# Half-slot x loads and stores, double-buffered statistics with a reordered vector schedule, weight signs moved to the vector engine, and tensor-engine warm-up matmuls

A Trainium2 kernel in raw Bass, reviewed for correctness before it was run.

## The reference

~~~python
import numpy as np
import jax
import jax.numpy as jnp
def _softmax(x, axis=-1):
    return jax.nn.softmax(x, axis=axis)
def _gelu(x):
    return jax.nn.gelu(x, approximate=True)
def _silu(x):
    return jax.nn.silu(x)
def _sigmoid(x):
    return jax.nn.sigmoid(x)
def _layernorm(x, axis=-1, eps=1e-05):
    m = jnp.mean(x, axis=axis, keepdims=True)
    v = jnp.var(x, axis=axis, keepdims=True)
    return (x - m) / jnp.sqrt(v + eps)
def _scatter_add(tgt, idx, src, axis=0):
    return tgt.at[idx].add(src)
def _segment_sum(src, seg, n):
    return jax.ops.segment_sum(src, seg, n)
kernel_name = 'mk_conv_preact_d1_conv_nchw256_r4_00f009'
def setup_inputs(seed: int=0):
    np.random.seed(seed)
    _w = jnp.asarray
    def _rec_inputs():
        import jax
        import jax.numpy as jnp
        _gk = jax.random.key(seed)
        x = -0.0002091 + 1 * jax.random.normal(jax.random.fold_in(_gk, 1), (32, 64, 56, 56), jnp.float32)
        return x
    x = _rec_inputs()
    def _L0_conv_setup():
        import jax, jax.numpy as jnp
        import numpy as np
        BOUND = 1.0
        key = jax.random.key(seed)
        kx, kw = jax.random.split(key)
        x = jax.random.normal(kx, (32, 64, 56, 56), dtype=jnp.float32)
        fan_in = 64 * 3 * 3
        fan_out = 64 * 3 * 3
        std = 2.0 * np.sqrt(2.0 / (fan_in + fan_out))
        W = jax.random.normal(kw, (64, 64, 3, 3), dtype=jnp.float32) * std
        return {'x': x, 'W': W}
    _L0_conv_all = _L0_conv_setup()
    _L0_conv_in = {k: v for k, v in _L0_conv_all.items() if k in ('W',)}
    del _L0_conv_all
    return {'x': x, 'L0_conv_W': _L0_conv_in['W']}
def reference(x, L0_conv_W):
    import jax
    import jax.numpy as jnp
    def _L0_conv_ref(x, W):
        import jax, jax.numpy as jnp
        import numpy as np
        BOUND = 1.0
        cw = jnp.clip(W, -BOUND, BOUND)
        bw = cw + jax.lax.stop_gradient(jnp.sign(W) - cw)
        out = jax.lax.conv_general_dilated(x, bw, window_strides=(1, 1), padding=((1, 1), (1, 1)), dimension_numbers=('NCHW', 'OIHW', 'NCHW'))
        return out
    def _gn(v, G=32, eps=1e-05):
        B_, C_, H_, W_ = v.shape
        g = v.reshape(B_, G, C_ // G, H_, W_)
        m = jnp.mean(g, axis=(2, 3, 4), keepdims=True)
        s = jnp.var(g, axis=(2, 3, 4), keepdims=True)
        return ((g - m) / jnp.sqrt(s + eps)).reshape(v.shape)
    def _ln_c(v, eps=1e-06):
        m = jnp.mean(v, axis=1, keepdims=True)
        s = jnp.var(v, axis=1, keepdims=True)
        return (v - m) / jnp.sqrt(s + eps)
    def _ln_t(v, eps=1e-05):
        m = jnp.mean(v, axis=-1, keepdims=True)
        s = jnp.var(v, axis=-1, keepdims=True)
        return (v - m) / jnp.sqrt(s + eps)
    def _to_tokens(v):
        B_, C_, H_, W_ = v.shape
        return v.reshape(B_, C_, H_ * W_).transpose(0, 2, 1)
    def _from_tokens(t, like):
        B_, C_, H_, W_ = like.shape
        return t.transpose(0, 2, 1).reshape(B_, C_, H_, W_)
    x = x + _L0_conv_ref(_gn(x), L0_conv_W)
    return x
_drawn_inputs = setup_inputs
def setup_inputs(seed=0):
    import zlib
    import numpy as np
    out = dict(_drawn_inputs(seed))
    spreads = {}
    factors = {}
    for name, (base, spread) in spreads.items():
        noise = np.random.default_rng([zlib.crc32(name.encode()), seed]).standard_normal(out[name].shape)
        drawn = base * np.exp(spread * noise) if base else spread * noise
        out[name] = jnp.asarray(drawn.astype(out[name].dtype))
    for name, factor in factors.items():
        out[name] = (out[name] * factor).astype(out[name].dtype)
    return out
~~~

## The kernel before

This version passed the check below.

~~~python
from contextlib import ExitStack
import concourse.bass as bass
from concourse import mybir
F32 = mybir.dt.float32
F16 = mybir.dt.float16
ALU = mybir.AluOpType
ACT = mybir.ActivationFunctionType
GROUPS = 32
EPS = 1e-5
SCALE = 2.0 ** 9
XRING = 4
TRING = 2
NRING = 2
def conv_preact_kernel(nc: bass.Bass, x: bass.AP, w: bass.AP, out: bass.AP):
    B, C, H, W = x.shape
    CO, _, KH, KW = w.shape
    assert 2 * C == 128 and CO == C and C // GROUPS == 2 and KH == KW == 3
    assert (C // GROUPS) * H * W * SCALE ** 2 < 65504.0 ** 2
    PAIRS = B // 2
    HW = H * W
    LEAD = 2
    PW = LEAD + W
    PHW = (H + 1) * PW
    BR = 8
    BN = BR * W
    NB = H // BR
    TAPS = KH * KW
    GR = [range(0, 2), range(2, 4), range(4, 6), range(6, 7)]
    NG = len(GR)
    assert BN <= 512 and H % BR == 0 and GR[-1][-1] == NB - 1
    assert PAIRS % XRING == 0 and PAIRS > XRING and XRING % TRING == 0 and TRING == NRING
    FIRST = [(0, 9), (9, 25), (25, 41), (41, 56)]
    REST = [(0, 28), (28, 56)]
    NF, NR = len(FIRST), len(REST)
    PIECE = 14
    def chunks(first):
        return FIRST if first else REST
    def chunks_done(pair, c):
        return (pair - 1) * NR + NF + c + 1
    def chunk_of_row(row, first):
        return next(c for c, (a, b) in enumerate(chunks(first)) if a <= row < b)
    x_pairs = x.rearrange("(n b) c h w -> n (b c) (h w)", b=2)
    out_pairs = out.rearrange("(n b) c h w -> n (b c) (h w)", b=2)
    with ExitStack() as ctx:
        def sb(name, shape, dt):
            return ctx.enter_context(nc.sbuf_tensor(name, shape, dt))
        def sem(name):
            return ctx.enter_context(nc.semaphore(name))
        xbuf = sb("xbuf", [128, XRING, HW], F32)
        xnorm = sb("xnorm", [128, NRING, HW], F32)
        halves = sb("halves", [128, TRING, 2, PHW], F16)
        w_raw = sb("w_raw", [CO, C * TAPS], F32)
        w_pos = sb("w_pos", [CO, C * TAPS], F32)
        w_neg = sb("w_neg", [CO, C * TAPS], F32)
        w_sign = sb("w_sign", [CO, TAPS, 2, C], F16)
        w_taps = sb("w_taps", [128, TAPS, CO], F16)
        ident = sb("ident", [CO, CO], F16)
        stats = sb("stats", [128, NB, 6], F32)
        own = sb("own", [128, 2], F32)
        other = sb("other", [128, 2], F32)
        half_mean, neg_mean, apart, within, square, var, std, inv, ratio, factor = [
            sb(name, [128, 1], F32) for name in
            ("half_mean", "neg_mean", "apart", "within", "square", "var", "std", "inv", "ratio", "factor")]
        coef = sb("coef", [128, XRING, 2], F32)
        zero = sb("zero", [128, 1], F32)
        warm = sb("warm", [128, 1], F32)
        psum = ctx.enter_context(nc.psum_tensor("psum", [128, 8, 512], F32))
        x0_loaded = [sem(f"x0_loaded{g}") for g in range(NG)]
        loaded = [sem(f"loaded{s}") for s in range(XRING)]
        stored = [sem(f"stored{s}") for s in range(XRING)]
        w_loaded = sem("w_loaded")
        w_step = sem("w_step")
        ident_step = sem("ident_step")
        zero_ready = sem("zero_ready")
        borders_ready = sem("borders_ready")
        w_turned = sem("w_turned")
        w_ready = sem("w_ready")
        blocks_ready = sem("blocks_ready")
        coef_step = sem("coef_step")
        var_ready = sem("var_ready")
        std_ready = sem("std_ready")
        coef_ready = sem("coef_ready")
        xnorm_ready = sem("xnorm_ready")
        hi_ready = sem("hi_ready")
        hi_a_ready = sem("hi_a_ready")
        lo_a_ready = sem("lo_a_ready")
        lo_b_ready = sem("lo_b_ready")
        conv_done = sem("conv_done")
        evacuated = sem("evacuated")
        def rows(t, a, b):
            return t[:, a * W:b * W].rearrange("p (h w) -> p h w", w=W)
        def inner(img, slot, lanes, a, b):
            v = halves[lanes, slot, img, :].rearrange("p (h w) -> p h w", w=PW)
            return v[:, a:b, LEAD:LEAD + W]
        LOW, HIGH, ALL = slice(0, 64), slice(64, 128), slice(0, 128)
        def loads_done(it, s):
            return 16 * (it + 1) if s else 16 * it
        block = ctx.enter_context(nc.Block())
        @block.sync
        def _(sp):
            for g, blocks in enumerate(GR):
                part = slice(blocks[0] * BN, (blocks[-1] + 1) * BN)
                sp.dma_start(xbuf[:, 0, part], x_pairs[0][:, part]).then_inc(x0_loaded[g], 16)
            for s in range(1, XRING):
                sp.dma_start(xbuf[:, s, :], x_pairs[s]).then_inc(loaded[s], 16)
            def store(it, s, parts):
                for groups in parts:
                    sp.wait_ge(evacuated, (it * XRING + s) * NG + groups[-1] + 1)
                    part = slice(GR[groups[0]][0] * BN, (GR[groups[-1]][-1] + 1) * BN)
                    sp.dma_start(out_pairs[it * XRING + s][:, part],
                                 xbuf[:, s, part]).then_inc(stored[s], 16)
            with sp.Fori(0, PAIRS // XRING - 1) as it:
                for s in range(XRING):
                    store(it, s, [range(0, 2), range(2, NG)])
                    sp.wait_ge(stored[s], (it + 1) * 32)
                    sp.dma_start(xbuf[:, s, :], x_pairs[(it + 1) * XRING + s]).then_inc(loaded[s], 16)
            last = PAIRS // XRING - 1
            for s in range(XRING):
                store(last, s, [range(g, g + 1) for g in range(NG)] if s == XRING - 1
                      else [range(0, 2), range(2, NG)])
            for s in range(XRING):
                n = NG if s == XRING - 1 else 2
                sp.wait_ge(stored[s], last * 32 + n * 16)
        @block.gpsimd
        def _(pool):
            nc.gpsimd.memset(ident[:], 0.0).then_inc(ident_step, 1)
            pool.wait_ge(ident_step, 1)
            nc.gpsimd.affine_select(out=ident[:], in_=ident[:], compare_op=ALU.not_equal, fill=1.0,
                                    base=0, pattern=[[-1, CO]], channel_multiplier=1).then_inc(ident_step, 1)
            fronts = halves[:].rearrange("p t i (h w) -> p (t i) h w", w=PW)[:, :, :, 0:LEAD]
            nc.gpsimd.memset(fronts, 0.0).then_inc(borders_ready, 1)
            pool.wait_ge(w_loaded, 16)
            nc.gpsimd.tensor_scalar(w_pos[:], w_raw[:], 0.0, None, ALU.is_gt).then_inc(w_step, 1)
            nc.gpsimd.tensor_scalar(w_neg[:], w_raw[:], 0.0, None, ALU.is_lt).then_inc(w_step, 1)
            pool.wait_ge(w_step, 2)
            for j in range(2):
                nc.gpsimd.tensor_tensor(w_sign[:, :, j, :],
                                        w_pos[:].rearrange("o (c t) -> o t c", t=TAPS),
                                        w_neg[:].rearrange("o (c t) -> o t c", t=TAPS),
                                        ALU.subtract).then_inc(w_step, 1)
            def lo_a(pair, slot, first):
                for c, (a, b) in enumerate(chunks(first)):
                    pool.wait_ge(hi_ready, c + 1 if first else chunks_done(pair, c))
                    piece = b - a if first else PIECE
                    for r in range(a, b, piece):
                        nc.gpsimd.tensor_tensor(inner(0, slot, LOW, r, r + piece),
                                                rows(xnorm[LOW, slot, :], r, r + piece),
                                                inner(1, slot, LOW, r, r + piece),
                                                ALU.subtract).then_inc(lo_a_ready, 1)
            lo_a(0, 0, True)
            lo_a(1, 1, False)
            with pool.Fori(1, PAIRS // TRING) as it:
                for s in range(TRING):
                    lo_a(it * TRING + s, s, False)
        PIECES = H // PIECE
        assert PIECES == NF and all(b % PIECE == 0 for _, b in REST)
        def pieces_done(pair, c, first):
            return c + 1 if first else pair * PIECES + REST[c][1] // PIECE
        @block.scalar
        def _(act):
            act.dma_start(w_raw[:], w.rearrange("o c h w -> o (c h w)")).then_inc(w_loaded, 16)
            def deviation(pair, s):
                act.wait_ge(var_ready, pair + 1)
                nc.scalar.activation(std[:], var[:], ACT.Sqrt,
                                     bias=zero[:]).then_inc(std_ready, 1)
            def normalise(pair, s, slot, a, b):
                nc.scalar.activation(xnorm[:, slot, a * W:b * W], xbuf[:, s, a * W:b * W], ACT.Identity,
                                     bias=coef[:, s, 1:2], scale=coef[:, s, 0:1]).then_inc(xnorm_ready, 1)
            def hi(slot, a, b):
                nc.scalar.copy(inner(1, slot, ALL, a, b),
                               rows(xnorm[:, slot, :], a, b)).then_inc(hi_ready, 1)
            def hi_a(slot, a, b):
                nc.scalar.copy(inner(0, slot, HIGH, a, b),
                               rows(xnorm[LOW, slot, :], a, b)).then_inc(hi_a_ready, 1)
            act.wait_ge(zero_ready, 1)
            nc.scalar.activation(warm[:], zero[:], ACT.Sqrt, bias=zero[:])
            act.wait_ge(w_turned, 1)
            nc.scalar.copy(w_taps[:, 0:8, :], psum[:, 0, :].rearrange("p (t o) -> p t o", o=CO)).then_inc(w_ready, 1)
            nc.scalar.copy(w_taps[:, 8, :], psum[:, 1, 0:CO]).then_inc(w_ready, 1)
            deviation(0, 0)
            act.wait_ge(coef_ready, 2)
            for c, (a, b) in enumerate(FIRST):
                normalise(0, 0, 0, a, b)
                act.wait_ge(xnorm_ready, c + 1)
                hi(0, a, b)
                hi_a(0, a, b)
            def pair_after(pair, s, slot, free):
                deviation(pair, s)
                act.wait_ge(coef_ready, 2 * (pair + 1))
                if free:
                    act.wait_ge(lo_b_ready, chunks_done(pair - NRING, NR - 1))
                for a, b in REST:
                    normalise(pair, s, slot, a, b)
                if free:
                    act.wait_ge(conv_done, (pair - TRING + 1) * NB)
                for c, (a, b) in enumerate(REST):
                    act.wait_ge(xnorm_ready, chunks_done(pair, c))
                    hi(slot, a, b)
                    hi_a(slot, a, b)
            deviation(1, 1)
            act.wait_ge(coef_ready, 4)
            for c, (a, b) in enumerate(REST):
                normalise(1, 1, 1, a, b)
                act.wait_ge(xnorm_ready, chunks_done(1, c))
                hi(1, a, b)
                hi_a(1, a, b)
            act.wait_ge(lo_b_ready, NF)
            pair_after(2, 2, 0, True)
            pair_after(3, 3, 1, True)
            with act.Fori(1, PAIRS // XRING) as it:
                for s in range(XRING):
                    pair_after(it * XRING + s, s, s % TRING, True)
        @block.vector
        def _(dve):
            nc.vector.memset(zero[:], 0.0).then_inc(zero_ready, 1)
            def block_stats(s, blocks):
                for n in blocks:
                    nc.vector.bn_stats(stats[:, n, :], xbuf[:, s, n * BN:(n + 1) * BN]).then_inc(blocks_ready, 1)
            STEPS = 10
            def wait_blocks(pair):
                dve.wait_ge(blocks_ready, (pair + 1) * NB)
            def aggregate():
                nc.vector.bn_aggr(own[:], stats[:]).then_inc(coef_step, 1)
            def swap(pair):
                dve.wait_ge(coef_step, pair * STEPS + 1)
                nc.vector.tensor_scalar(half_mean[:], own[:, 0:1], -0.5, None, ALU.mult).then_inc(coef_step, 1)
                nc.vector.stream_shuffle(other[:], own[:], [i ^ 1 for i in range(32)]).then_inc(coef_step, 1)
            def combine(pair):
                dve.wait_ge(coef_step, pair * STEPS + 3)
                nc.vector.tensor_scalar(apart[:], own[:, 0:1], other[:, 0:1], 0.5 / SCALE,
                                        ALU.subtract, ALU.mult).then_inc(coef_step, 1)
                nc.vector.tensor_scalar(within[:], own[:, 1:2], other[:, 1:2], 0.5 / SCALE ** 2,
                                        ALU.add, ALU.mult).then_inc(coef_step, 1)
                nc.vector.tensor_scalar(neg_mean[:], other[:, 0:1], -0.5, half_mean[:],
                                        ALU.mult, ALU.add).then_inc(coef_step, 1)
            def between(pair):
                dve.wait_ge(coef_step, pair * STEPS + 6)
                nc.vector.tensor_scalar(square[:], apart[:], apart[:], EPS / SCALE ** 2,
                                        ALU.mult, ALU.add).then_inc(coef_step, 1)
            def variance(pair):
                dve.wait_ge(coef_step, pair * STEPS + 7)
                nc.vector.tensor_tensor(var[:], within[:], square[:], ALU.add).then_inc(var_ready, 1)
            def inverse(pair):
                dve.wait_ge(std_ready, pair + 1)
                nc.vector.reciprocal(inv[:], std[:]).then_inc(coef_step, 1)
            def newton_a(pair):
                dve.wait_ge(coef_step, pair * STEPS + 8)
                nc.vector.tensor_scalar(ratio[:], var[:], inv[:], inv[:], ALU.mult, ALU.mult).then_inc(coef_step, 1)
            def newton_b(pair):
                dve.wait_ge(coef_step, pair * STEPS + 9)
                nc.vector.tensor_scalar(factor[:], ratio[:], -0.5, 1.5, ALU.mult, ALU.add).then_inc(coef_step, 1)
            def scale_and_bias(pair, s):
                dve.wait_ge(coef_step, pair * STEPS + 10)
                nc.vector.tensor_scalar(coef[:, s, 0:1], factor[:], inv[:], None, ALU.mult).then_inc(coef_ready, 1)
                nc.vector.tensor_scalar(coef[:, s, 1:2], factor[:], inv[:], neg_mean[:],
                                        ALU.mult, ALU.mult).then_inc(coef_ready, 1)
            def lo_b(pair, slot, c, first=False):
                a, b = chunks(first)[c]
                dve.wait_ge(hi_ready, c + 1 if first else chunks_done(pair, c))
                dve.wait_ge(lo_a_ready, pieces_done(pair, c, first))
                nc.vector.tensor_tensor(inner(1, slot, LOW, a, b), rows(xnorm[HIGH, slot, :], a, b),
                                        inner(1, slot, HIGH, a, b), ALU.subtract).then_inc(lo_b_ready, 1)
            def evacuate(pair, s, g):
                b0, n = GR[g][0], len(GR[g])
                dve.wait_ge(conv_done, pair * NB + b0 + n)
                x_part = xbuf[:, s, b0 * BN:(b0 + n) * BN].rearrange("p (n m) -> p n m", m=BN)
                nc.vector.scalar_tensor_tensor(x_part, psum[:, b0:b0 + n, 0:BN], 1.0 / SCALE, x_part,
                                               ALU.mult, ALU.add).then_inc(evacuated, 1)
            for g, blocks in enumerate(GR):
                dve.wait_ge(x0_loaded[g], 16)
                block_stats(0, blocks)
            wait_blocks(0)
            aggregate()
            swap(0)
            combine(0)
            between(0)
            variance(0)
            inverse(0)
            newton_a(0)
            newton_b(0)
            scale_and_bias(0, 0)
            dve.wait_ge(loaded[1], loads_done(0, 1))
            block_stats(1, range(0, 3))
            lo_b(0, 0, 0, True)
            block_stats(1, range(3, NB))
            wait_blocks(1)
            aggregate()
            swap(1)
            combine(1)
            between(1)
            variance(1)
            lo_b(0, 0, 1, True)
            inverse(1)
            dve.wait_ge(loaded[2], loads_done(0, 2))
            block_stats(2, range(0, 1))
            newton_a(1)
            lo_b(0, 0, 2, True)
            newton_b(1)
            block_stats(2, range(1, 2))
            scale_and_bias(1, 1)
            block_stats(2, range(2, 3))
            lo_b(0, 0, 3, True)
            def pair_step(it, s, more, most, ahead):
                pair = it * XRING + s
                slot2, slot3 = (s + 2) % XRING, (s + 3) % XRING
                if most:
                    block_stats(slot2, range(3, NB))
                    wait_blocks(pair + 2)
                evacuate(pair, s, 0)
                if most:
                    aggregate()
                if more:
                    lo_b(pair + 1, (s + 1) % TRING, 0)
                if most:
                    swap(pair + 2)
                evacuate(pair, s, 1)
                if most:
                    combine(pair + 2)
                if more:
                    lo_b(pair + 1, (s + 1) % TRING, 1)
                if most:
                    between(pair + 2)
                if ahead:
                    dve.wait_ge(loaded[slot3], loads_done(it + (s + 3) // XRING, slot3))
                    block_stats(slot3, range(0, 1))
                if most:
                    variance(pair + 2)
                evacuate(pair, s, 2)
                if most:
                    inverse(pair + 2)
                if ahead:
                    block_stats(slot3, range(1, 2))
                if most:
                    newton_a(pair + 2)
                if ahead:
                    block_stats(slot3, range(2, 3))
                if most:
                    newton_b(pair + 2)
                evacuate(pair, s, 3)
                if most:
                    scale_and_bias(pair + 2, slot2)
            with dve.Fori(0, PAIRS // XRING - 1) as it:
                for s in range(XRING):
                    pair_step(it, s, True, True, True)
            for s in range(XRING):
                pair_step(PAIRS // XRING - 1, s, s + 1 < XRING, s + 2 < XRING, s + 3 < XRING)
        @block.tensor
        def _(pe):
            pe.wait_ge(ident_step, 2)
            pe.wait_ge(w_step, 4)
            for t in range(TAPS):
                mm = pe.matmul(psum[:, t // 8, (t % 8) * CO:(t % 8 + 1) * CO],
                               w_sign[:, t, :, :].rearrange("o j c -> o (j c)"), ident[:],
                               start=True, stop=True)
            mm.then_inc(w_turned, 1)
            ORDER = sorted(range(TAPS), key=lambda t: abs(t // KW - 1))
            def convolve(pair, slot, first=False, banks_used=True):
                for n in range(NB):
                    last_row = min((n + 1) * BR, H - 1)
                    c = chunk_of_row(last_row, first)
                    if n == 0 or c != chunk_of_row(min(n * BR, H - 1), first):
                        done = c + 1 if first else chunks_done(pair, c)
                        pe.wait_ge(hi_a_ready, done)
                        pe.wait_ge(lo_a_ready, pieces_done(pair, c, first))
                        pe.wait_ge(lo_b_ready, done)
                    if banks_used and n in [g[0] for g in GR]:
                        g = [g[0] for g in GR].index(n)
                        pe.wait_ge(evacuated, (pair - 1) * NG + g + 1)
                    for k, t in enumerate(ORDER):
                        dy, dx = t // KW - 1, t % KW - 1
                        a, b = max(n * BR, -dy), min((n + 1) * BR, H - dy)
                        for img, cols in enumerate((LOW, HIGH)):
                            at = (a + dy) * PW + LEAD + dx
                            v = halves[:, slot, img, at:at + (b - a) * PW].rearrange("p (h w) -> p h w", w=PW)
                            mm = pe.matmul(psum[cols, n, (a - n * BR) * W:(b - n * BR) * W], w_taps[:, t, :],
                                           v[:, :, 0:W],
                                           start=(k == 0), stop=(k == TAPS - 1))
                    mm.then_inc(conv_done, 1)
            pe.wait_ge(w_ready, 2)
            pe.wait_ge(borders_ready, 1)
            convolve(0, 0, first=True, banks_used=False)
            convolve(1, 1)
            with pe.Fori(1, PAIRS // TRING) as it:
                for s in range(TRING):
                    convolve(it * TRING + s, s)
_INS = ["x", "L0_conv_W"]
def kernel(**inputs):
    import numpy as _np
    import concourse.bacc as _bacc
    from concourse import mybir as _mybir
    from concourse.bass_utils import run_bass_kernel_spmd as _run
    nc = _bacc.Bacc("TRN2", target_bir_lowering=False, num_devices=1)
    arrays, args = {}, []
    for name in _INS:
        a = _np.ascontiguousarray(inputs[name])
        arrays[f"in_{name}_dram"] = a
        args.append(nc.dram_tensor(f"in_{name}_dram", a.shape, _mybir.dt.from_np(a.dtype), kind="ExternalInput").ap())
    shape = tuple(inputs["x"].shape)
    args.append(nc.dram_tensor("out_0_dram", shape, _mybir.dt.float32, kind="ExternalOutput").ap())
    conv_preact_kernel(nc, *args)
    r = _run(nc, [arrays], core_ids=[0])
    return r.results[0]["out_0_dram"]
~~~

## The change

The change lets a ring slot of `xbuf` refill in two halves, so a new pair's first half can load while the old pair's second half is still being evacuated. Statistics get a second buffer, so the vector engine can gather the blocks of pair p+3 while it finishes the coefficients of pair p+2 and evacuates pair p. The weight signs are now made by two vector instructions instead of four on GpSimd. Ten throw-away matmuls into the unused PSUM bank keep the tensor engine busy before the first convolution.

~~~diff
--- before.py
+++ after.py
@@ -10,8 +10,9 @@
 SCALE = 2.0 ** 9
 XRING = 4
 TRING = 2
 NRING = 2
+WARM_UP = 10
 def conv_preact_kernel(nc: bass.Bass, x: bass.AP, w: bass.AP, out: bass.AP):
     B, C, H, W = x.shape
     CO, _, KH, KW = w.shape
     assert 2 * C == 128 and CO == C and C // GROUPS == 2 and KH == KW == 3
@@ -26,8 +27,12 @@
     NB = H // BR
     TAPS = KH * KW
     GR = [range(0, 2), range(2, 4), range(4, 6), range(6, 7)]
     NG = len(GR)
+    PARTS = [range(0, 2), range(2, NG)]
+    NP = len(PARTS)
+    def part_of(groups):
+        return slice(GR[groups[0]][0] * BN, (GR[groups[-1]][-1] + 1) * BN)
     assert BN <= 512 and H % BR == 0 and GR[-1][-1] == NB - 1
     assert PAIRS % XRING == 0 and PAIRS > XRING and XRING % TRING == 0 and TRING == NRING
     FIRST = [(0, 9), (9, 25), (25, 41), (41, 56)]
     REST = [(0, 28), (28, 56)]
@@ -50,13 +55,12 @@
         xnorm = sb("xnorm", [128, NRING, HW], F32)
         halves = sb("halves", [128, TRING, 2, PHW], F16)
         w_raw = sb("w_raw", [CO, C * TAPS], F32)
         w_pos = sb("w_pos", [CO, C * TAPS], F32)
-        w_neg = sb("w_neg", [CO, C * TAPS], F32)
-        w_sign = sb("w_sign", [CO, TAPS, 2, C], F16)
+        w_sign = sb("w_sign", [CO, TAPS, C], F16)
         w_taps = sb("w_taps", [128, TAPS, CO], F16)
         ident = sb("ident", [CO, CO], F16)
-        stats = sb("stats", [128, NB, 6], F32)
+        stats = sb("stats", [128, 2, NB, 6], F32)
         own = sb("own", [128, 2], F32)
         other = sb("other", [128, 2], F32)
         half_mean, neg_mean, apart, within, square, var, std, inv, ratio, factor = [
             sb(name, [128, 1], F32) for name in
@@ -65,10 +69,11 @@
         zero = sb("zero", [128, 1], F32)
         warm = sb("warm", [128, 1], F32)
         psum = ctx.enter_context(nc.psum_tensor("psum", [128, 8, 512], F32))
         x0_loaded = [sem(f"x0_loaded{g}") for g in range(NG)]
-        loaded = [sem(f"loaded{s}") for s in range(XRING)]
-        stored = [sem(f"stored{s}") for s in range(XRING)]
+        loaded = [[sem(f"loaded{s}_{h}") for h in range(NP)] for s in range(XRING)]
+        stored = [[sem(f"stored{s}_{h}") for h in range(NP)] for s in range(XRING)]
+        last_stored = sem("last_stored")
         w_loaded = sem("w_loaded")
         w_step = sem("w_step")
         ident_step = sem("ident_step")
         zero_ready = sem("zero_ready")
@@ -97,48 +102,39 @@
             return 16 * (it + 1) if s else 16 * it
         block = ctx.enter_context(nc.Block())
         @block.sync
         def _(sp):
-            for g, blocks in enumerate(GR):
-                part = slice(blocks[0] * BN, (blocks[-1] + 1) * BN)
+            for g in range(NG):
+                part = part_of([g])
                 sp.dma_start(xbuf[:, 0, part], x_pairs[0][:, part]).then_inc(x0_loaded[g], 16)
             for s in range(1, XRING):
-                sp.dma_start(xbuf[:, s, :], x_pairs[s]).then_inc(loaded[s], 16)
-            def store(it, s, parts):
-                for groups in parts:
-                    sp.wait_ge(evacuated, (it * XRING + s) * NG + groups[-1] + 1)
-                    part = slice(GR[groups[0]][0] * BN, (GR[groups[-1]][-1] + 1) * BN)
-                    sp.dma_start(out_pairs[it * XRING + s][:, part],
-                                 xbuf[:, s, part]).then_inc(stored[s], 16)
+                for h, groups in enumerate(PARTS):
+                    part = part_of(groups)
+                    sp.dma_start(xbuf[:, s, part], x_pairs[s][:, part]).then_inc(loaded[s][h], 16)
+            def store(pair, s, groups, done):
+                sp.wait_ge(evacuated, pair * NG + groups[-1] + 1)
+                part = part_of(groups)
+                sp.dma_start(out_pairs[pair][:, part], xbuf[:, s, part]).then_inc(done, 16)
             with sp.Fori(0, PAIRS // XRING - 1) as it:
                 for s in range(XRING):
-                    store(it, s, [range(0, 2), range(2, NG)])
-                    sp.wait_ge(stored[s], (it + 1) * 32)
-                    sp.dma_start(xbuf[:, s, :], x_pairs[(it + 1) * XRING + s]).then_inc(loaded[s], 16)
-            last = PAIRS // XRING - 1
+                    pair = it * XRING + s
+                    for h, groups in enumerate(PARTS):
+                        store(pair, s, groups, stored[s][h])
+                        sp.wait_ge(stored[s][h], (it + 1) * 16)
+                        part = part_of(groups)
+                        sp.dma_start(xbuf[:, s, part], x_pairs[pair + XRING][:, part]).then_inc(loaded[s][h], 16)
             for s in range(XRING):
-                store(last, s, [range(g, g + 1) for g in range(NG)] if s == XRING - 1
-                      else [range(0, 2), range(2, NG)])
-            for s in range(XRING):
-                n = NG if s == XRING - 1 else 2
-                sp.wait_ge(stored[s], last * 32 + n * 16)
+                for groups in PARTS if s < XRING - 1 else [range(g, g + 1) for g in range(NG)]:
+                    store(PAIRS - XRING + s, s, groups, last_stored)
+            sp.wait_ge(last_stored, 16 * ((XRING - 1) * NP + NG))
         @block.gpsimd
         def _(pool):
             nc.gpsimd.memset(ident[:], 0.0).then_inc(ident_step, 1)
             pool.wait_ge(ident_step, 1)
             nc.gpsimd.affine_select(out=ident[:], in_=ident[:], compare_op=ALU.not_equal, fill=1.0,
                                     base=0, pattern=[[-1, CO]], channel_multiplier=1).then_inc(ident_step, 1)
             fronts = halves[:].rearrange("p t i (h w) -> p (t i) h w", w=PW)[:, :, :, 0:LEAD]
             nc.gpsimd.memset(fronts, 0.0).then_inc(borders_ready, 1)
-            pool.wait_ge(w_loaded, 16)
-            nc.gpsimd.tensor_scalar(w_pos[:], w_raw[:], 0.0, None, ALU.is_gt).then_inc(w_step, 1)
-            nc.gpsimd.tensor_scalar(w_neg[:], w_raw[:], 0.0, None, ALU.is_lt).then_inc(w_step, 1)
-            pool.wait_ge(w_step, 2)
-            for j in range(2):
-                nc.gpsimd.tensor_tensor(w_sign[:, :, j, :],
-                                        w_pos[:].rearrange("o (c t) -> o t c", t=TAPS),
-                                        w_neg[:].rearrange("o (c t) -> o t c", t=TAPS),
-                                        ALU.subtract).then_inc(w_step, 1)
             def lo_a(pair, slot, first):
                 for c, (a, b) in enumerate(chunks(first)):
                     pool.wait_ge(hi_ready, c + 1 if first else chunks_done(pair, c))
                     piece = b - a if first else PIECE
@@ -212,16 +208,22 @@
                     pair_after(it * XRING + s, s, s % TRING, True)
         @block.vector
         def _(dve):
             nc.vector.memset(zero[:], 0.0).then_inc(zero_ready, 1)
+            dve.wait_ge(w_loaded, 16)
+            nc.vector.tensor_scalar(w_pos[:], w_raw[:], 0.0, -1.0, ALU.is_gt, ALU.add).then_inc(w_step, 1)
+            dve.wait_ge(w_step, 1)
+            nc.vector.scalar_tensor_tensor(w_sign[:], w_raw[:].rearrange("o (c t) -> o t c", t=TAPS), 0.0,
+                                           w_pos[:].rearrange("o (c t) -> o t c", t=TAPS),
+                                           ALU.is_ge, ALU.add).then_inc(w_step, 1)
             def block_stats(s, blocks):
                 for n in blocks:
-                    nc.vector.bn_stats(stats[:, n, :], xbuf[:, s, n * BN:(n + 1) * BN]).then_inc(blocks_ready, 1)
+                    nc.vector.bn_stats(stats[:, s % 2, n, :], xbuf[:, s, n * BN:(n + 1) * BN]).then_inc(blocks_ready, 1)
             STEPS = 10
             def wait_blocks(pair):
                 dve.wait_ge(blocks_ready, (pair + 1) * NB)
-            def aggregate():
-                nc.vector.bn_aggr(own[:], stats[:]).then_inc(coef_step, 1)
+            def aggregate(s):
+                nc.vector.bn_aggr(own[:], stats[:, s % 2]).then_inc(coef_step, 1)
             def swap(pair):
                 dve.wait_ge(coef_step, pair * STEPS + 1)
                 nc.vector.tensor_scalar(half_mean[:], own[:, 0:1], -0.5, None, ALU.mult).then_inc(coef_step, 1)
                 nc.vector.stream_shuffle(other[:], own[:], [i ^ 1 for i in range(32)]).then_inc(coef_step, 1)
@@ -269,91 +271,99 @@
             for g, blocks in enumerate(GR):
                 dve.wait_ge(x0_loaded[g], 16)
                 block_stats(0, blocks)
             wait_blocks(0)
-            aggregate()
+            aggregate(0)
             swap(0)
             combine(0)
             between(0)
             variance(0)
             inverse(0)
             newton_a(0)
             newton_b(0)
             scale_and_bias(0, 0)
-            dve.wait_ge(loaded[1], loads_done(0, 1))
-            block_stats(1, range(0, 3))
+            def part_loaded(it, s, h):
+                dve.wait_ge(loaded[s][h], loads_done(it, s))
+            def stats_of(it, s, blocks):
+                for n in blocks:
+                    for h, groups in enumerate(PARTS):
+                        if n == GR[groups[0]][0]:
+                            part_loaded(it, s, h)
+                    block_stats(s, [n])
+            stats_of(0, 1, range(0, 3))
             lo_b(0, 0, 0, True)
-            block_stats(1, range(3, NB))
+            stats_of(0, 1, range(3, NB))
             wait_blocks(1)
-            aggregate()
+            aggregate(1)
             swap(1)
             combine(1)
             between(1)
             variance(1)
             lo_b(0, 0, 1, True)
             inverse(1)
-            dve.wait_ge(loaded[2], loads_done(0, 2))
-            block_stats(2, range(0, 1))
+            stats_of(0, 2, range(0, 1))
             newton_a(1)
             lo_b(0, 0, 2, True)
             newton_b(1)
-            block_stats(2, range(1, 2))
+            stats_of(0, 2, range(1, 2))
             scale_and_bias(1, 1)
-            block_stats(2, range(2, 3))
+            stats_of(0, 2, range(2, 5))
             lo_b(0, 0, 3, True)
-            def pair_step(it, s, more, most, ahead):
+            stats_of(0, 2, range(5, NB))
+            wait_blocks(2)
+            def pair_step(it, s, lo, coefs, blocks):
                 pair = it * XRING + s
-                slot2, slot3 = (s + 2) % XRING, (s + 3) % XRING
-                if most:
-                    block_stats(slot2, range(3, NB))
-                    wait_blocks(pair + 2)
+                slot1, slot2, slot3 = (s + 1) % TRING, (s + 2) % XRING, (s + 3) % XRING
+                turn3 = it + (s + 3) // XRING
+                def after_next(step, *args):
+                    if coefs:
+                        step(*args)
+                def third(n):
+                    if blocks:
+                        stats_of(turn3, slot3, [n])
+                after_next(aggregate, slot2)
+                third(0)
+                after_next(swap, pair + 2)
+                third(1)
+                after_next(combine, pair + 2)
                 evacuate(pair, s, 0)
-                if most:
-                    aggregate()
-                if more:
-                    lo_b(pair + 1, (s + 1) % TRING, 0)
-                if most:
-                    swap(pair + 2)
+                after_next(between, pair + 2)
+                third(2)
+                after_next(variance, pair + 2)
+                if lo:
+                    lo_b(pair + 1, slot1, 0)
+                after_next(inverse, pair + 2)
                 evacuate(pair, s, 1)
-                if most:
-                    combine(pair + 2)
-                if more:
-                    lo_b(pair + 1, (s + 1) % TRING, 1)
-                if most:
-                    between(pair + 2)
-                if ahead:
-                    dve.wait_ge(loaded[slot3], loads_done(it + (s + 3) // XRING, slot3))
-                    block_stats(slot3, range(0, 1))
-                if most:
-                    variance(pair + 2)
+                after_next(newton_a, pair + 2)
+                third(3)
+                after_next(newton_b, pair + 2)
+                third(4)
+                after_next(scale_and_bias, pair + 2, slot2)
+                if lo:
+                    lo_b(pair + 1, slot1, 1)
                 evacuate(pair, s, 2)
-                if most:
-                    inverse(pair + 2)
-                if ahead:
-                    block_stats(slot3, range(1, 2))
-                if most:
-                    newton_a(pair + 2)
-                if ahead:
-                    block_stats(slot3, range(2, 3))
-                if most:
-                    newton_b(pair + 2)
+                third(5)
+                third(6)
+                if blocks:
+                    wait_blocks(pair + 3)
                 evacuate(pair, s, 3)
-                if most:
-                    scale_and_bias(pair + 2, slot2)
             with dve.Fori(0, PAIRS // XRING - 1) as it:
                 for s in range(XRING):
                     pair_step(it, s, True, True, True)
             for s in range(XRING):
                 pair_step(PAIRS // XRING - 1, s, s + 1 < XRING, s + 2 < XRING, s + 3 < XRING)
         @block.tensor
         def _(pe):
             pe.wait_ge(ident_step, 2)
-            pe.wait_ge(w_step, 4)
+            pe.wait_ge(w_step, 2)
             for t in range(TAPS):
-                mm = pe.matmul(psum[:, t // 8, (t % 8) * CO:(t % 8 + 1) * CO],
-                               w_sign[:, t, :, :].rearrange("o j c -> o (j c)"), ident[:],
-                               start=True, stop=True)
+                for lanes in (LOW, HIGH):
+                    mm = pe.matmul(psum[lanes, t // 8, (t % 8) * CO:(t % 8 + 1) * CO],
+                                   w_sign[:, t, :], ident[:], start=True, stop=True)
             mm.then_inc(w_turned, 1)
+            for _ in range(WARM_UP):
+                pe.matmul(psum[LOW, 7, :], w_sign[:, 0, :], w_sign[:].rearrange("o t c -> o (t c)")[:, 0:512],
+                          start=True, stop=True)
             ORDER = sorted(range(TAPS), key=lambda t: abs(t // KW - 1))
             def convolve(pair, slot, first=False, banks_used=True):
                 for n in range(NB):
                     last_row = min((n + 1) * BR, H - 1)
~~~

## The check

The check is the build for the chip, then a run in the instruction-level simulator with its race detector on. The run must end, and the outputs must be finite and agree with the reference within bounds. The ways it can end:

A. it passes
B. a data race: two accesses to the same memory (SBUF, PSUM or DRAM) that nothing orders, a PSUM bank conflict among them
C. a semaphore race: a wait that different increments can meet, or an increment or clear that is not ordered with a wait and can change what the wait sees
D. deadlock or hang: instructions wait on each other for ever, whether the build finds the cycle, the simulator stops, or the run times out
E. NaN or inf turns up in an output or on the way
F. wrong values: finite, but they differ from the reference by more than the check allows
G. a read of memory that was never written or still holds another tile's data, or an access out of bounds
H. the build refuses the kernel: no space, an operand or instruction that the hardware rules do not allow, or a check of the builder such as low-precision accumulation
I. the chip stops the program with an error

## The review, before the run

**Half-slot ring.** `part_of` gives columns 0:1792 (blocks 0–3) and 1792:3136 (blocks 4–6).
- A half reloads only after `store` waits on `evacuated` at pair*4+2 or pair*4+4, and then on `stored[s][h]` at (it+1)*16. Each of these semaphores has one DMA in flight.
- ACT's second chunk, rows 28–56, reaches into the first half, rows 0–32. `evacuate(pair, s, 1)` needs conv block 3, whose last row 32 needs chunk 1. The normalise reads are therefore finished before the reload.
- `stats_of` waits on half 0 at n=0 and half 1 at n=4. With `turn3`, slot 3 in the tail needs 64, which is one initial load plus three reloads. Slot 0 needs 48, from three reloads.
- `last_stored` collects 3*2+4 = 10 stores and is waited on once, at 160, so no partial count is trusted.

**Statistics.** Pair parity equals slot parity.
- `wait_blocks(pair + 3)` comes before the last evacuation of each step that gathers blocks, and the next step's `aggregate` reads that same pair. At start-up `wait_blocks(2)` is 21 = 3*7.
- Overwriting `stats[:, (s+3) % 2]` follows the previous step's `swap`, which waited for the aggregate that read it.
- `coef_step` still makes 1+2+3+1+1+1+1 = 10 increments per pair, in the same order.

**Deadlock.**
- In step p, `third(0)` and `third(4)` need reloads released by evacuations of step p-1.
- `inverse(p+2)` needs ACT to get past `pair_after(p+1)`. That waits on `coef_ready` from step p-1, `lo_b_ready` of pair p-1 and `conv_done` of pair p-1. None of these needs a later vector instruction.
- `evacuate(p, ...)` needs `lo_b(p)`, issued in step p-1 or at start-up.
- At the start, ACT issues the `w_raw` DMA before any wait, and DVE writes `zero` before waiting on `w_loaded`.
- In the tail, `s+1`, `s+2` and `s+3 < XRING` switch off exactly the missing pairs.

**Least trusted: reuse of `neg_mean`.** `combine(p+2)` writes it, and `scale_and_bias(p+1)` read it in the previous step.
- Formerly `lo_b` of that same pair came in between. It waited on `hi_ready`, which follows ACT's `coef_ready` wait. Now `combine` precedes that `lo_b`.
- What remains is vector program order, plus waits on later vector instructions: `wait_blocks`, then `coef_step` from `aggregate`. The engine is a strict FIFO, and this is a write after a read, not the stale read-after-write that the Trainium skill's VectorE page warns about. A wait on a later completion covers the earlier read. `conv_done`, raised only by a block's last matmul, relies on the same principle on the tensor engine.
- A similar case is ACT's `hi_a(0, 41, 56)` read of `xnorm` slot 0 against `normalise(2, ...)`. Coefficients of pair 2 now follow only evacuation 1. ACT's intervening `xnorm_ready` waits on pair 1's later normalises order it.
- `inv` and `factor` stay covered through `std_ready`, because ACT waited on `coef_ready` of the earlier pair before the next `deviation`.

**Weight signs.** `w_pos` is (w>0)-1, and `w_sign` is (w>=0)+`w_pos`. This gives 1, 0 and -1 for positive, zero and negative weights. `dve.wait_ge(w_step, 1)` orders the read of `w_pos`, and PE waits for 2, the new total.

**Transposes and warm-up.**
- K=64, M=64 outputs at partitions 0 and 64 fill the same [128, 64] blocks as before. The convolution already uses outputs that start at 64.
- The last matmul, t=8 HIGH, raises `w_turned`, and matmuls complete in order.
- Warm-ups read the finished `w_sign` (512 of 576 columns) and write bank 7. The convolution uses banks 0–6, and ACT reads banks 0 and 1 at that time. The Trainium skill's PSUM page limits one matmul to a 2 KiB bank, and 512 fp32 fits exactly.
- The repeated bank 7 writes are all TensorE, in order, and never read.

**Other checks.** About 40 semaphores are used of the 256 on the core, of which some are reserved. SBUF use is near 108 KiB per partition. Convolution and normalisation arithmetic are unchanged, and no new read touches unwritten bytes.

Chances: A 87, B 6, C 1, D 2, E 0.5, F 1, G 0.5, H 1.5, I 0.5.

Forecast: A

## The result

The version passed the check.

## An earlier try

An earlier version of this change failed with a data race:

~~~text
RaceCondition: Single-core race (core 0)
WRITE(stats) without proper synchronization with prior op READ(stats) which is DVE instruction #55, but this WRITE is only synchronized with DVE instructions through #54.
Prior Instruction I-569 : DVE BNStatsAggregate out=[dt.float32@own_set:[[2, 128], [1, 2]]] in=[dt.float32@stats_set:[[42, 128], [1, 42]]]  update:S[coef_step]++1
Current Instruction I-575 : DVE BNStats wait:S[loaded3_0]>=R[DVE_tmp_572] out=[dt.float32@stats_set:[[42, 128], [1, 6]]] in=[dt.float32@xbuf_set+9408:[[12544, 128], [1, 448]]]  update:S[blocks_ready]++1
~~~

From that version to this one:

~~~diff
--- before.py
+++ after.py
@@ -59,7 +59,7 @@
         w_sign = sb("w_sign", [CO, TAPS, C], F16)
         w_taps = sb("w_taps", [128, TAPS, CO], F16)
         ident = sb("ident", [CO, CO], F16)
-        stats = sb("stats", [128, NB, 6], F32)
+        stats = sb("stats", [128, 2, NB, 6], F32)
         own = sb("own", [128, 2], F32)
         other = sb("other", [128, 2], F32)
         half_mean, neg_mean, apart, within, square, var, std, inv, ratio, factor = [
@@ -217,12 +217,12 @@
                                            ALU.is_ge, ALU.add).then_inc(w_step, 1)
             def block_stats(s, blocks):
                 for n in blocks:
-                    nc.vector.bn_stats(stats[:, n, :], xbuf[:, s, n * BN:(n + 1) * BN]).then_inc(blocks_ready, 1)
+                    nc.vector.bn_stats(stats[:, s % 2, n, :], xbuf[:, s, n * BN:(n + 1) * BN]).then_inc(blocks_ready, 1)
             STEPS = 10
             def wait_blocks(pair):
                 dve.wait_ge(blocks_ready, (pair + 1) * NB)
-            def aggregate():
-                nc.vector.bn_aggr(own[:], stats[:]).then_inc(coef_step, 1)
+            def aggregate(s):
+                nc.vector.bn_aggr(own[:], stats[:, s % 2]).then_inc(coef_step, 1)
             def swap(pair):
                 dve.wait_ge(coef_step, pair * STEPS + 1)
                 nc.vector.tensor_scalar(half_mean[:], own[:, 0:1], -0.5, None, ALU.mult).then_inc(coef_step, 1)
@@ -272,7 +272,7 @@
                 dve.wait_ge(x0_loaded[g], 16)
                 block_stats(0, blocks)
             wait_blocks(0)
-            aggregate()
+            aggregate(0)
             swap(0)
             combine(0)
             between(0)
@@ -293,7 +293,7 @@
             lo_b(0, 0, 0, True)
             stats_of(0, 1, range(3, NB))
             wait_blocks(1)
-            aggregate()
+            aggregate(1)
             swap(1)
             combine(1)
             between(1)
@@ -320,7 +320,7 @@
                 def third(n):
                     if blocks:
                         stats_of(turn3, slot3, [n])
-                after_next(aggregate)
+                after_next(aggregate, slot2)
                 third(0)
                 after_next(swap, pair + 2)
                 third(1)
~~~

## Which parts matter

Each of these was run through the same check:

- the change without its part at lines 216 to 223 (from `def block_stats(s, blocks):`) of the kernel before: was refused by the build ("AssertionError: bn_stats output free size must be 6, got 42 /   line 404, in kernel: conv_preact_kernel(nc, *args) /   line 209, in conv_preact_kernel: @block.vector")

## Why

**Statistics buffer: decided by a run.** In `pair_step`, three calls stand in this order: `after_next(aggregate, slot2)`, `third(0)`, `after_next(swap, pair + 2)`.
- The earlier try had this order with one buffer, `stats = sb("stats", [128, NB, 6], F32)`. Its `bn_aggr` read all 42 floats, and the next `bn_stats` wrote block 0 with only a wait on `loaded3_0`.
- The source offset 9408 is 3*3136, so the write is block 0 of slot 3, the `third(0)` call where s is 0. The race detector found it ordered through #54 only, one short of the aggregate at #55. The first wait that covers the aggregate is in `swap`, after the write.
- In this version the aggregate reads `stats[:, s % 2]` for `slot2`, and the write goes to the parity of `slot3`, which always differs.
- The written half was last read by the aggregate of pair p+1 in the previous step. That step's `swap` waited on `dve.wait_ge(coef_step, pair * STEPS + 1)`, so the read is complete. At start-up `swap(0)` and `swap(1)` do the same.
- `XRING` is 4, so pair parity equals slot parity. An odd ring would break that.

The version without the `block_stats` part was refused by the build: `stats[:, n, :]` on the wider tensor gives 7*6 = 42 elements. That shows that allocation and indexing must change together. It says nothing about order.

**Coefficient scratch.** `combine` writes `neg_mean`, which `scale_and_bias` read one step earlier. Between them, `wait_blocks(pair + 3)` waits on `third(5)` and `third(6)`, which come after that read on the same engine. The tool's phrase "synchronized with DVE instructions through #54" fits such prefix ordering: a wait on a later completion covers earlier instructions.

**Half-slot reload.** A half is reloaded after `sp.wait_ge(evacuated, pair * NG + groups[-1] + 1)` and then `sp.wait_ge(stored[s][h], (it + 1) * 16)`.
- Half 0 is rows 0 to 31, and ACT's second normalise chunk starts at row 28. The wait for evacuation 1 requires conv block 3, whose last row 32 requires chunk 1, so that read is over.
- Using `groups[0]` in the wait would let the store run before blocks 2 and 3 were evacuated (not run).
- Each `stored[s][h]` and each `loaded[s][h]` has at most one DMA in flight at a time. `last_stored` is shared by ten stores but is waited on only at its full total, 160.

**Counts.** Slot 3 reaches 64 from one load and three reloads; slot 0 reaches 48 from three reloads. `w_step` now gets two increments and PE waits for 2. Leaving the old 4 would hang PE (not run).

**No deadlock.** Take step p on the vector engine.
- `third(0)` and `third(4)` wait for reloads released by evacuations 1 and 3 of step p-1, issued earlier on the same engine.
- `inverse` waits for ACT, which must first finish `pair_after(p+1)`. That needs `coef_ready` from step p-1 and `lo_b_ready` and `conv_done` of pair p-1, none of which depends on a later vector instruction.
- Gathering four pairs ahead before evacuating would wait on a reload that needs a later evacuation on the same engine (not run).

**Weights and warm-up.** (w>0)-1+(w>=0) is the sign, zero included. Warm-up output goes to bank 7, while `NB` is 7, so the convolution uses banks 0 to 6. ACT reads banks 0 and 1 at that time.

**Not settled.** Only the statistics buffer has a failing run beside the passing one. The other points rest on reading plus one pass.

## On a chip

The pass shows order and values in the simulator, not whether the ten warm-up matmuls or the new schedule save time. The Trainium skill's TensorE page says the array clock is released after about 3.4 µs of activity in a free-running window; ten cold 512-column matmuls take about 4.3 µs by its figures, so how many convolution matmuls start at the full clock would have to be measured on the chip.

## The review in hindsight

The forecast was right. The deciding step is "Overwriting `stats[:, (s+3) % 2]` follows the previous step's `swap`, which waited for the aggregate that read it." A wait between the write and the aggregate that last read the same memory is what the earlier try lacked, and the review tied it to a wait in the code.

The ranking was less good. The review named `neg_mean` as least trusted and gave the statistics buffer one sentence and two short bullets. It did not point out that `third(0)` now directly follows `aggregate` with no `coef_step` wait between them, so that safety there rests wholly on the two parities being different. The diff shows that adjacency.

Its statement that "A wait on a later completion covers the earlier read" carries the `neg_mean` argument, and the wording of the tool message agrees with it.

## What to carry to other kernels

When work for the next item is moved up between a read of a scratch buffer and the wait that proves the read complete, look for a write to that buffer in the gap. Program order on one engine did not satisfy the race detector here, even for a write after a read. With a second buffer, check that the last read of the half being written is already covered by a wait, and that the buffer index follows the item through every loop and tail. Change the allocation and all indexing together: the build refused the version that changed one without the other.
